# A change to a kernel

A Trainium2 kernel in raw Bass. Each change is traced through the code before it is run; then its result is given, and at the end why.

## The inputs

From the reference program:

~~~python
kernel_name = 'mk_cond_resid_d2_seqx_r8_54c99b'
~~~

The reference program's inputs, by name, type and shape:

~~~text
x: float32 [64, 32, 512]
itok_B_8_3872: int32 [64]
itok_B_2_6: int32 [64]
L0_cond_log_dt: float32 [32]
L0_cond_C: float32 [32, 64, 2]
L0_cond_log_A_real: float32 [32, 64]
L0_cond_A_imag: float32 [32, 64]
L0_cond_D: float32 [32]
L1_cond_W_gate: float32 [1376, 512]
L1_cond_W_up: float32 [1376, 512]
L1_cond_W_down: float32 [512, 1376]
L1_cond_A_gate: float32 [1, 16, 16, 512]
L1_cond_B_gate: float32 [1, 16, 1376, 16]
L1_cond_A_up: float32 [1, 16, 16, 512]
L1_cond_B_up: float32 [1, 16, 1376, 16]
L1_cond_A_down: float32 [1, 16, 16, 1376]
L1_cond_B_down: float32 [1, 16, 512, 16]
~~~

## The kernel

This version passes the check below. Parts that the changes do not touch are left out, as marked.

~~~python
from contextlib import ExitStack
import concourse.bass as bass
from concourse import mybir
F32 = mybir.dt.float32
F32R = mybir.dt.float32r
I32 = mybir.dt.int32
ALU = mybir.AluOpType
ACT = mybir.ActivationFunctionType
P = 128
NB, NH, NL = 64, 32, 512
KB = NL // P
NM = 64
NF = 1376
FB = -(-NF // P)
Q = 32
FLAST = NF - (FB - 1) * P
R = 16
BT = 4
NT = NB // BT
LR = BT * R
CH = [(0, 512), (512, 512), (1024, NF - 1024)]
NC = len(CH)
BLK = [(0, 4), (4, 4), (8, 3)]
WG = 2 * NF
BW = WG + NL
AW = KB * 2 * R + FB * R
DA_W = 288
DB_W = NL - DA_W
RC = 4
PAIRS = NH // 2
PA, PB = 32, 16
HG = 8
NG = NH // HG
LOG2E, LN2_HI = 1.4426950408889634, 0.693359375
LN2_LO = 0.6931471805599453 - LN2_HI
PI = 3.141592653589793
PI_HI = 3.140625
PI_LO = PI - PI_HI
MAGIC = 12582912.0
ABS_BITS = 0x7FFFFFFF
SCALE = 0.5
N_PRM = 6
def chunk_col(c, up):
    return 2 * CH[c][0] + up * CH[c][1]
def program(nc, xT, xr, wgu, wd, atab, btab, prm, lens, idx, out):
    top = ExitStack()
    with top:
        def sem(name):
            return top.enter_context(nc.semaphore(name))
        def sb(scope, name, shape, dt=F32):
            return scope.enter_context(nc.sbuf_tensor(name, shape, dt))
        xrow = nc.dram_tensor("xrow", (P, NL), F32, kind="Internal")
        hrow = nc.dram_tensor("hrow", (FB * P, P), F32, kind="Internal")
        kpad = nc.dram_tensor("kpad", (NH, P + NL), F32, kind="Internal")
# ... lines 55 to 64 left out
        with ExitStack() as pk:
# ... lines 66 to 71 left out
            small = sb(pk, "small", [P, 37, NH])
            lvec = sb(pk, "lvec", [P, PA + PB])
            sgn = sb(pk, "sgn", [P, 1])
            half_pi = sb(pk, "half_pi", [P, 1])
            prm_sb = sb(pk, "prm_sb", [P, N_PRM, NH])
        wd_hi = sb(top, "wd_hi", [P, FB, NL + LR], F32R)
        with ExitStack() as landing:
# ... lines 79 to 113 left out
        ps_g = [top.enter_context(nc.psum_tensor(f"ps_g{i}", [P, 512], F32)) for i in range(2)]
        ps_u = [top.enter_context(nc.psum_tensor(f"ps_u{i}", [P, 512], F32)) for i in range(2)]
        ps_da = top.enter_context(nc.psum_tensor("ps_da", [P, 512], F32))
        ps_db = top.enter_context(nc.psum_tensor("ps_db", [P, 512], F32))
        ps_x = [top.enter_context(nc.psum_tensor(f"ps_x{i}", [P, 512], F32)) for i in range(2)]
        ps_k = [ps_da, ps_db]
        ps_c = [ps_g[0], ps_g[1], ps_u[0], ps_u[1]]
        prm_in, len_in, idx_in = sem("prm_in"), sem("len_in"), sem("idx_in")
        x_in = [sem(f"x_in{g}") for g in range(NG)]
        consts, ident_s, amask_ok, amaskw_ok, amask_ps, amaskt_ok = (
            sem("consts"), sem("ident_s"), sem("amask_ok"), sem("amaskw_ok"), sem("amask_ps"), sem("amaskt_ok"))
        dar_ok = sem("dar_ok")
        phase_done, mask_done = sem("phase_done"), sem("mask_done")
        steps = sem("steps")
        scaled = sem("scaled")
        mag_done, trig_in, trig_done = sem("mag_done"), sem("trig_in"), sem("trig_done")
        ang_in, ang_out, tab_ready = sem("ang_in"), sem("ang_out"), sem("tab_ready")
        k_ps, k_ready, zero_out = sem("k_ps"), sem("k_ready"), sem("zero_out")
        k_out = [sem(f"k_out{g}") for g in range(NG)]
        toep_in = [sem(f"toep_in{i}") for i in range(RC)]
        um_in = [sem(f"um_in{i}") for i in range(RC)]
        conv_ps, x1_ok = sem("conv_ps"), sem("x1_ok")
        x0_hi, x0_lo, x0_sel = sem("x0_hi"), sem("x0_lo"), sem("x0_sel")
        a_in = sem("a_in")
        ag_ok = sem("ag_ok")
        b_in = [sem("b_in0"), sem("b_in1")]
        bd_in = sem("bd_in")
        b_hi, b_lo = sem("b_hi"), sem("b_lo")
        bd_hi, bd_lo = sem("bd_hi"), sem("bd_lo")
        ad_hi, ad_lo = sem("ad_hi"), sem("ad_lo")
        xt_ok, xhi_ok, xlo_ok = sem("xt_ok"), sem("xhi_ok"), sem("xlo_ok")
# ... lines 145 to 154 left out
        def wait(eng, s, v):
            if not isinstance(v, int) or v > 0:
                eng.wait_ge(s, v)
        def tiles(eng, body):
            body(0, 0, True, False)
            with eng.Fori(0, NT // 2 - 1) as a:
                body(a, 1, False, False)
                body(a + 1, 0, False, False)
            body(NT // 2 - 1, 1, False, True)
        def b_rows(slot):
            return slice(slot * LR, (slot + 1) * LR)
        def chunk_uses(a, q, c):
            return NC * a + (NC * q + c) // 2
# ... lines 168 to 177 left out
        NP_GU = KB * NC
        NP_POOL = NP_GU
        w_in = [sem(f"w_in{n}") for n in range(len(pieces))]
        w_top, w_rem_pool, w_rem_dve = sem("w_top"), sem("w_rem_pool"), sem("w_rem_dve")
        DT, NAR, DAR, DAI = 8, 9, 10, 11
        def taps_rows(g):
            return bass.AP(tensor=kpad, offset=g * HG * (P + NL) + P, ap=[[PB, PA], [P + NL, HG], [1, PB]])
        def shifted_taps(pair):
            return bass.AP(tensor=kpad, offset=pair * (2 * (P + NL)) + 1, ap=[[1, P], [P + NL, 2], [1, NL]])
        block = top.enter_context(nc.Block())
        @block.sync
        def _(sp):
            def load_piece(n):
                sp.dma_start(pieces[n][1], pieces[n][0]).then_inc(w_in[n], 16)
            def load_x(g, half):
                h0, nh = g * HG + half * (HG // 2), HG // 2
                w = KB * NB
                sp.dma_start(x[:, h0:h0 + nh, :, :].rearrange("p h k b -> p (h k b)"),
                             xT[:, h0 * w:(h0 + nh) * w]).then_inc(x_in[g], 16)
            def store_taps(g):
                sp.wait_ge(k_ready, g + 1)
                sp.dma_start(taps_rows(g), k_sb[:, g, :, :]).then_inc(k_out[g], 16)
            def load_toep(pair, slot, group):
                sp.wait_ge(k_out[group], 16)
                wait(sp, conv_ps, pair - RC + 1)
                sp.dma_start(toep[:, slot, :, :], shifted_taps(pair)).then_inc(toep_in[slot], 16)
            def load_um(pair, slot, first):
                if not first:
                    sp.wait_ge(conv_ps, pair - RC + 1)
                sp.dma_start(um[:, slot, :], xr[bass.ds(pair * P, P), :]).then_inc(um_in[slot], 16)
            def indices(a, q):
                return [sp.value_load(idx_sb[0:1, bass.ds((2 * a + q) * BT + b, 1)], min_val=0, max_val=15)
                        for b in range(BT)]
            def load_a(a, q, ids):
                wait(sp, ag_ok, 2 * a + q)
                wait(sp, ad_lo, 2 * a + q)
                for b in range(BT):
                    src = atab[bass.ds(ids[b], 1), :, :].rearrange("a p n -> (a p) n")
                    sp.dma_start(a_raw[:, b, :], src).then_inc(a_in, 16)
            sp.dma_start(prm_sb[:, :, :], prm.rearrange("p (a h) -> p a h", a=N_PRM)).then_inc(prm_in, 16)
            sp.dma_start(len_i[:, :], lens.partition_broadcast(P)).then_inc(len_in, 16)
            sp.dma_start(idx_sb[0:1, :], idx.partition_broadcast(1)).then_inc(idx_in, 16)
# ... lines 220 to 244 left out
            def load_b(a, q, c, ids):
                n = NC * (2 * a + q) + c
                wait(sp, b_lo, 2 * n - 2)
                slot, w = (NC * q + c) % 2, 2 * CH[c][1]
                for b in range(BT):
                    src = btab[bass.ds(ids[b], 1), :, chunk_col(c, 0):chunk_col(c, 0) + w].rearrange("a r n -> (a r) n")
                    sp.dma_start(b_raw[slot * LR + b * R:slot * LR + (b + 1) * R, 0:w], src).then_inc(b_in[slot], 16)
            def load_bd(a, q, ids):
                wait(sp, bd_lo, 2 * a + q)
                for b in range(BT):
                    src = btab[bass.ds(ids[b], 1), :, WG:BW].rearrange("a r n -> (a r) n")
                    sp.dma_start(bd_raw[b * R:(b + 1) * R, :], src).then_inc(bd_in, 16)
            def store_x(t):
                sp.wait_ge(xsq_ok, t + 1)
                for part in range(P // Q):
                    src = x_sq[part * Q:(part + 1) * Q, :].rearrange("q (k j p) -> q k j p", p=Q, k=KB)
                    into = bass.AP(tensor=xrow, offset=part * Q, ap=[[NL, Q], [P, KB], [Q * NL, P // Q], [1, Q]])
                    sp.dma_start(into, src).then_inc(xrow_out, 16)
            def load_y(t, slot):
                sp.wait_ge(xrow_out, 16 * (P // Q) * (t + 1))
                sp.dma_start(y_sb[:, slot, :], xrow.ap()[:, :]).then_inc(y_in, 16)
            def store(a, q):
                t = 2 * a + q
                sp.wait_ge(y_ok, 2 * t + 2)
                sp.dma_start(out[bass.ds(t * P, P), :], y_sb[:, q, :]).then_inc(y_out, 16)
# ... lines 270 to 282 left out
            def store_h(t, c):
                col, w = CH[c]
                sp.wait_ge(hsq_ok, NC * t + c)
                for part in range(P // Q):
                    rows = x_sq if c == 1 else h_sq
                    src = rows[part * Q:(part + 1) * Q, 0:w].rearrange("q (f t) -> q f t", t=Q)
                    into = bass.AP(tensor=hrow, offset=col * P + part * Q, ap=[[P, Q], [Q * P, w // Q], [1, Q]])
                    sp.dma_start(into, src).then_inc(h_out, 16)
            def load_h(t, c):
                f0, nf = BLK[c]
                full = nf if c < NC - 1 else nf - 1
                sp.wait_ge(h_out, 16 * (P // Q) * (NC * t + c))
                src = bass.AP(tensor=hrow, offset=f0 * P * P, ap=[[P, P], [P * P, full], [1, P]])
                sp.dma_start(h_raw[c % 2][:, 0:full, :], src).then_inc(h_in[c], 16)
                if full < nf:
                    sp.dma_start(h_raw[c % 2][0:FLAST, full, :],
                                 hrow.ap()[(f0 + full) * P:(f0 + full) * P + FLAST, :]).then_inc(h_in[c], 16)
# ... lines 300 to 328 left out
            sp.wait_ge(y_out, 16 * (NT + 1))
        @block.gpsimd
        def _(pool):
            nc.gpsimd.memset(zeros[:, :], 0.0).then_inc(consts, 1)
            nc.gpsimd.iota(lvec[:, 0:PA], pattern=[[PB, PA]], base=0, channel_multiplier=0,
                           allow_small_or_imprecise_dtypes=True).then_inc(consts, 1)
            nc.gpsimd.iota(lvec[:, PA:PA + PB], pattern=[[1, PB]], base=0, channel_multiplier=0,
                           allow_small_or_imprecise_dtypes=True).then_inc(consts, 1)
            nc.gpsimd.iota(lcol[:, :], pattern=[[P, KB]], base=0, channel_multiplier=1,
                           allow_small_or_imprecise_dtypes=True).then_inc(consts, 1)
            nc.gpsimd.memset(half_pi[:, :], PI / 2).then_inc(consts, 1)
            nc.gpsimd.memset(ident[:, :], 0.0).then_inc(ident_s, 1)
            pool.wait_ge(ident_s, 1)
            nc.gpsimd.affine_select(out=ident[:, :], in_=ident[:, :], compare_op=ALU.not_equal, fill=1.0, base=0,
                                    pattern=[[-1, P]], channel_multiplier=1).then_inc(ident_s, 1)
            nc.gpsimd.memset(amask[:, :], SCALE).then_inc(amask_ok, 1)
            pool.wait_ge(amask_ok, 1)
            for h in range(2):
                v = amask[h * LR:(h + 1) * LR, :]
                nc.gpsimd.affine_select(out=v, in_=v, compare_op=ALU.is_ge, fill=0.0, base=0,
                                        pattern=[[-R, BT]], channel_multiplier=1).then_inc(amask_ok, 1)
            pool.wait_ge(amask_ok, 3)
            for h in range(2):
                v = amask[h * LR:(h + 1) * LR, :]
                nc.gpsimd.affine_select(out=v, in_=v, compare_op=ALU.is_ge, fill=0.0, base=R - 1,
                                        pattern=[[R, BT]], channel_multiplier=-1).then_inc(amask_ok, 1)
            def rem_part(n):
                pool.wait_ge(w_top, n + 1)
                nc.gpsimd.tensor_tensor(pieces[n][3], pieces[n][1], pieces[n][2].bitcast(F32),
                                        ALU.subtract).then_inc(w_rem_pool, 1)
            def pack_a(t):
                src = a_raw[:, :, 0:KB * 2 * R].rearrange("p b (k r) -> p k b r", r=R)
                nc.gpsimd.tensor_copy(a_gu[:, :, :, :], src).then_inc(ag_ok, 1)
            pool.wait_ge(k_ready, NG)
            for n in range(2 * KB):
                rem_part(n)
            pool.wait_ge(a_in, 16 * BT)
            pack_a(0)
            for n in range(2 * KB, NP_POOL):
                rem_part(n)
            def body(a, q, first, last):
                if not last:
                    t = 2 * a + q + 1
                    pool.wait_ge(xsq_ok, t)
                    pool.wait_ge(xlo_ok, t)
                    pool.wait_ge(a_ps, t)
                    pool.wait_ge(a_in, 16 * BT * (t + 1))
                    pool.wait_ge(x1_ok, PAIRS)
                    nc.gpsimd.tensor_copy(xt[:, :, :].rearrange("p k (h b) -> p k h b", b=BT),
                                          x[:, :, :, bass.ds(t * BT, BT)].rearrange("p h k b -> p k h b")
                                          ).then_inc(xt_ok, 1)
                    pack_a(t)
            tiles(pool, body)
        @block.scalar
        def _(act):
            def top_part(n):
                act.wait_ge(w_in[n], 16)
                nc.scalar.copy(pieces[n][2], pieces[n][1]).then_inc(w_top, 1)
            def magnitudes(g):
                for h in range(g * HG, (g + 1) * HG):
                    ins = nc.scalar.activation(gg[:, g, h - g * HG, :], lvec[:, :], ACT.Exp, scale=small[:, DAR, h:h + 1])
                ins.then_inc(mag_done, 1)
            def trig(g):
                s = g % 2
                act.wait_ge(trig_in, g + 1)
                if g >= 2:
                    act.wait_ge(k_ps, g - 1)
                nc.scalar.activation(e1[0:NM, s, :, :], ab[0:NM, s, :, :], ACT.Sin, bias=half_pi[0:NM, :],
                                     scale=-1.0).then_inc(trig_done, 1)
                nc.scalar.activation(e1[NM:P, s, :, :], rr[NM:P, s, :, :], ACT.Sin).then_inc(trig_done, 1)
                nc.scalar.activation(e2[0:NM, s, :, :], rr[0:NM, s, :, 0:PA], ACT.Sin).then_inc(trig_done, 1)
                nc.scalar.activation(e2[NM:P, s, :, :], ab[NM:P, s, :, 0:PA], ACT.Sin, bias=half_pi[NM:P, :],
                                     scale=-1.0).then_inc(trig_done, 1)
            act.wait_ge(amask_ok, 5)
            nc.scalar.copy(amask_w[:, :, :], amask[0:LR, :].unsqueeze(1).broadcast_to([LR, NH, BT])).then_inc(amaskw_ok, 1)
            act.wait_ge(consts, 5)
            act.wait_ge(dar_ok, 1)
            magnitudes(0)
            act.wait_ge(ang_in, 1)
            nc.scalar.activation(small[:, 16, :], small[:, 14, :], ACT.Sin).then_inc(ang_out, 1)
            nc.scalar.activation(small[:, 17, :], small[:, 15, :], ACT.Sin, bias=half_pi[:, :],
                                 scale=-1.0).then_inc(ang_out, 1)
# ... lines 411 to 422 left out
            def x_hi_part(a, q, first):
                t = 2 * a + q
                act.wait_ge(xt_ok, t + 2)
                wait(act, u_ps, NC * t)
                nc.scalar.copy(x_hi[:, :, :], xt[:, :, :]).then_inc(xhi_ok, 1)
            def b_hi_part(a, q, c, up):
                n = NC * (2 * a + q) + c
                slot, w = (NC * q + c) % 2, CH[c][1]
                if up == 0:
                    act.wait_ge(b_in[slot], 16 * BT * (chunk_uses(a, q, c) + 1))
                wait(act, u_ps if up else g_ps, n)
                nc.scalar.copy(b_spl[b_rows(slot), up, 0:w], b_raw[b_rows(slot), up * w:(up + 1) * w]).then_inc(b_hi, 1)
# ... lines 435 to 437 left out
            def ht_hi_part(t, c):
                f0, nf = BLK[c]
                raw, full = h_raw[c % 2], nf if c < NC - 1 else nf - 1
                if c == 0:
                    act.wait_ge(h_in[c], 16 * t)
                    act.wait_ge(down_ps, t)
                else:
                    act.wait_ge(h_in[c], 16 * (1 + nf - full) * (t + 1))
                nc.scalar.copy(ht_hi[:, f0:f0 + full, :], raw[:, 0:full, :]).then_inc(hthi_ok, 1)
                if full < nf:
                    nc.scalar.copy(ht_hi[0:FLAST, f0 + full, :], raw[0:FLAST, full, :]).then_inc(hthi_ok, 1)
            def turned_hi_part(c):
                f0, nf = BLK[c]
                ps, full = ps_x[c // 2], nf if c < NC - 1 else nf - 1
                act.wait_ge(ht_ps, c + 1)
                nc.scalar.copy(ht_hi[:, f0:f0 + full, :],
                               ps[:, 0:full * P].rearrange("p (f t) -> p f t", t=P)).then_inc(hthi_ok, 1)
                if full < nf:
                    nc.scalar.copy(ht_hi[0:FLAST, f0 + full, :], ps[0:FLAST, full * P:nf * P]).then_inc(hthi_ok, 1)
            def body(a, q, first, last):
# ... lines 458 to 470 left out
                def silu(c):
                    n = NC * t + c
                    act.wait_ge(g_ps, n + 1)
                    if first and c == 1:
                        act.wait_ge(ht_ps, 1)
                    elif last and c == 2:
                        act.wait_ge(ht_ps, 2)
                    else:
                        wait(act, hsq_ok, n - 1)
                    s, w = (NC * q + c) % 2, CH[c][1]
                    nc.scalar.activation(h_act[:, 0:w], ps_g[s][:, 0:w], ACT.Silu).then_inc(silu_ok, 1)
# ... lines 482 to 511 left out
                else:
                    x_hi_part(na, nq, False)
                    b_hi_part(na, nq, 0, 0)
                    b_hi_part(na, nq, 0, 1)
                    ht_hi_part(t, 1)
            def td_hi_part(t):
                act.wait_ge(td_ps, t + 1)
                wait(act, y_ps, t)
                nc.scalar.copy(td_hi[:, :], ps_x[1][:, 0:P]).then_inc(tdhi_ok, 1)
# ... lines 521 to 529 left out
        def _(dve):
            count = [0]
            def chain(ins, now, beside=None, i=0):
                count[0] += 1
                ins.then_inc(steps, 1)
                mine = count[0]
                if beside is not None:
                    beside(i)
                if now:
                    dve.wait_ge(steps, mine)
            def behind(done, back):
                if len(done) >= back:
                    dve.wait_ge(steps, done[-back])
            def side(ins, done):
                count[0] += 1
                ins.then_inc(steps, 1)
                done.append(count[0])
            def step(ins, now=True):
                chain(ins, now)
            def sm(i, n=1):
                return small[:, i:i + n, :]
            V = nc.vector
            def exp_parts(src, at, n, beside=None):
                def step(ins, i):
                    chain(ins, True, beside, i)
                q_, s_, r_, k_ = sm(at, n), sm(at + n, n), sm(at + 2 * n, n), sm(at + 3 * n, n)
                step(V.tensor_scalar(r_, src, 88.0, -87.0, ALU.min, ALU.max), 0)
                step(V.tensor_scalar(s_, r_, LOG2E, MAGIC + 127.0, ALU.mult, ALU.add), 1)
                step(V.tensor_scalar(k_, s_, MAGIC + 127.0, None, ALU.subtract), 2)
                step(V.tensor_scalar(s_.bitcast(I32), s_.bitcast(I32), 23, None, ALU.logical_shift_left), 3)
                step(V.scalar_tensor_tensor(out=r_, in0=k_, scalar=-LN2_HI, in1=r_, op0=ALU.mult, op1=ALU.add), 4)
                step(V.scalar_tensor_tensor(out=r_, in0=k_, scalar=-LN2_LO, in1=r_, op0=ALU.mult, op1=ALU.add), 5)
                step(V.tensor_scalar(q_, r_, 1 / 5040, None, ALU.mult), 6)
                for i, c in enumerate((1 / 720, 1 / 120, 1 / 24, 1 / 6, 1 / 2, 1.0), 7):
                    step(V.scalar_tensor_tensor(out=q_, in0=q_, scalar=c, in1=r_, op0=ALU.add, op1=ALU.mult), i)
                return q_, s_
            half_done, residue_done = [], []
            def stt(o, i, i0, s, i1, op0, op1):
                step(V.scalar_tensor_tensor(out=sm(o), in0=sm(i0), scalar=s, in1=i1, op0=op0, op1=op1))
            step(V.memset(sgn[0:NM, :], 1.0), False)
            step(V.memset(sgn[NM:P, :], -1.0), False)
            prm_ = lambda i, n=1: prm_sb[:, i:i + n, :]
            dve.wait_ge(prm_in, 16)
            AI2, C1AI, C0AI, N2, WR, WI, U = 22, 23, 24, 25, 26, 27, 28
            def mode_step(i):
                C0, C1, AI = prm_(3), prm_(4), prm_(2)
                ops = (lambda: V.tensor_tensor(sm(AI2), AI, AI, ALU.mult),
                       lambda: V.tensor_tensor(sm(C1AI), C1, AI, ALU.mult),
                       lambda: V.tensor_tensor(sm(C0AI), C0, AI, ALU.mult))
                if i < len(ops):
                    side(ops[i](), residue_done)
            def residue_step(i):
                C0, C1 = prm_(3), prm_(4)
                ops = (lambda: V.tensor_tensor(sm(N2), sm(NAR), sm(NAR), ALU.mult),
                       lambda: V.tensor_tensor(sm(WR), C0, sm(NAR), ALU.mult),
                       lambda: V.tensor_tensor(sm(N2), sm(N2), sm(AI2), ALU.add),
                       lambda: V.tensor_tensor(sm(WI), C1, sm(NAR), ALU.mult),
                       lambda: V.reciprocal(sm(N2), sm(N2)),
                       lambda: V.tensor_tensor(sm(WR), sm(C1AI), sm(WR), ALU.subtract),
                       lambda: V.scalar_tensor_tensor(out=sm(WI), in0=sm(WI), scalar=-1.0, in1=sm(C0AI), op0=ALU.mult,
                                                      op1=ALU.subtract),
                       lambda: V.tensor_tensor(sm(WR), sm(WR), sm(N2), ALU.mult),
                       lambda: V.tensor_tensor(sm(WI), sm(WI), sm(N2), ALU.mult),
                       lambda: V.tensor_scalar(sm(U), sm(WR), sgn[:, :], 2.0, ALU.mult, ALU.mult),
                       lambda: V.tensor_scalar(sm(U + 1), sm(WI), sgn[:, :], -2.0, ALU.mult, ALU.mult),
                       lambda: V.tensor_scalar(sm(U + 2), sm(WI), -2.0, None, ALU.mult),
                       lambda: V.tensor_scalar(sm(U + 3), sm(WR), -2.0, None, ALU.mult))
                if i < len(ops):
                    behind(residue_done, 2)
                    side(ops[i](), residue_done)
            q_, s_ = exp_parts(prm_(0, 2), 0, 2, mode_step)
            step(V.scalar_tensor_tensor(out=sm(8, 2), in0=q_, scalar=1.0, in1=s_, op0=ALU.add, op1=ALU.mult))
            V.scalar_tensor_tensor(out=sm(DAR), in0=sm(NAR), scalar=-1.0, in1=sm(DT), op0=ALU.mult,
                                   op1=ALU.mult).then_inc(dar_ok, 1)
            step(V.tensor_tensor(sm(DAI), prm_(2), sm(DT), ALU.mult))
            dve.wait_ge(consts, 5)
            def phase_step(g, i):
                s = g % 2
                hs = slice(g * HG, (g + 1) * HG)
                shape = [P, HG, PA + PB]
                t_, r_, a_ = th[:, s], rr[:, s], ab[:, s]
                if i > 0:
                    dve.wait_ge(phase_done, 5 * g + i)
                if i == 0:
                    ins = V.tensor_tensor(r_, small[:, DAI, hs].unsqueeze(2).broadcast_to(shape),
                                          lvec[:, :].unsqueeze(1).broadcast_to(shape), ALU.mult)
                elif i == 1:
                    ins = V.tensor_scalar(t_, r_, 1 / PI, MAGIC, ALU.mult, ALU.add)
                elif i == 2:
                    ins = V.tensor_scalar(a_, t_, MAGIC, None, ALU.subtract)
                elif i == 3:
                    ins = V.scalar_tensor_tensor(out=r_, in0=a_, scalar=-PI_HI, in1=r_, op0=ALU.mult, op1=ALU.add)
                elif i == 4:
                    ins = V.scalar_tensor_tensor(out=r_, in0=a_, scalar=-PI_LO, in1=r_, op0=ALU.mult, op1=ALU.add)
                else:
                    ins = V.tensor_scalar(a_.bitcast(I32), r_.bitcast(I32), ABS_BITS, None, ALU.bitwise_and)
                ins.then_inc(phase_done if i < 5 else trig_in, 1)
            def phases(g, first=0):
                for i in range(first, 6):
                    phase_step(g, i)
            def length_mask_step(i):
                if i == 0:
                    dve.wait_ge(len_in, 16)
                    V.tensor_copy(len_f[:, :], len_i[:, :]).then_inc(mask_done, 1)
                elif i <= KB:
                    if i == 1:
                        dve.wait_ge(mask_done, 1)
                    V.tensor_scalar(lmask[:, i - 1, :], len_f[:, :], lcol[:, i - 1:i], None,
                                    ALU.is_gt).then_inc(mask_done, 1)
            def half_step(i):
                behind(half_done, 1)
                ops = (lambda: V.tensor_scalar(sm(12), sm(DAI), 0.5, None, ALU.mult),
                       lambda: V.tensor_scalar(sm(13), sm(12), 1 / PI, MAGIC, ALU.mult, ALU.add),
                       lambda: V.tensor_scalar(sm(13), sm(13), MAGIC, None, ALU.subtract),
                       lambda: V.scalar_tensor_tensor(out=sm(14), in0=sm(13), scalar=-PI_HI, in1=sm(12), op0=ALU.mult,
                                                      op1=ALU.add),
                       lambda: V.scalar_tensor_tensor(out=sm(14), in0=sm(13), scalar=-PI_LO, in1=sm(14), op0=ALU.mult,
                                                      op1=ALU.add))
                if i < len(ops):
                    side(ops[i](), half_done)
                else:
                    V.tensor_scalar(sm(15).bitcast(I32), sm(14).bitcast(I32), ABS_BITS, None,
                                    ALU.bitwise_and).then_inc(ang_in, 1)
            def beside(i):
                if i < 6:
                    half_step(i)
                    phase_step(0, i)
                else:
                    residue_step(2 * i - 12)
                    residue_step(2 * i - 11)
            dve.wait_ge(dar_ok, 1)
            q_, s_ = exp_parts(sm(DAR), 0, 1, beside)
            SI, CO, EM, S2, C2, SC, XR, YI, PROD = 16, 17, 4, 19, 18, 21, 5, 6, 32
            dve.wait_ge(steps, count[0])
            dve.wait_ge(ang_out, 2)
            e1_0, e2_0, g_0 = e1[:, 0], e2[:, 0], gg[:, 0]
            def signs(i):
                dve.wait_ge(mag_done, 1)
                V.scalar_tensor_tensor(out=g_0.bitcast(I32), in0=th[:, 0].bitcast(I32), scalar=31, in1=g_0.bitcast(I32),
                                       op0=ALU.logical_shift_left, op1=ALU.bitwise_xor).then_inc(scaled, 1)
            def scaled_e1(i):
                dve.wait_ge(trig_done, 2)
                dve.wait_ge(scaled, 1)
                V.tensor_tensor(e1_0, e1_0, g_0, ALU.mult).then_inc(tab_ready, 1)
            def scaled_e2(i):
                dve.wait_ge(trig_done, 4)
                V.tensor_tensor(e2_0, e2_0, g_0[:, :, 0:PA], ALU.mult).then_inc(scaled, 1)
            step(V.tensor_tensor(sm(EM), q_, s_, ALU.mult), False)
            step(V.tensor_tensor(sm(S2), sm(SI), sm(SI), ALU.mult), False)
            chain(V.tensor_tensor(sm(SC), sm(SI), sm(CO), ALU.mult), True, signs)
            step(V.scalar_tensor_tensor(out=sm(EM), in0=s_, scalar=-1.0, in1=sm(EM), op0=ALU.add, op1=ALU.add), False)
            step(V.tensor_scalar(sm(C2), sm(S2), -2.0, 1.0, ALU.mult, ALU.add), False)
            step(V.tensor_scalar(sm(SC), sm(SC), 2.0, None, ALU.mult))
            step(V.tensor_tensor(sm(XR), sm(C2), sm(EM), ALU.mult), False)
            chain(V.scalar_tensor_tensor(out=sm(YI), in0=sm(EM), scalar=1.0, in1=sm(SC), op0=ALU.add, op1=ALU.mult),
                  True, scaled_e1)
            chain(V.scalar_tensor_tensor(out=sm(XR), in0=sm(S2), scalar=-2.0, in1=sm(XR), op0=ALU.mult, op1=ALU.add),
                  True, scaled_e2)
            step(V.tensor_tensor(sm(PROD, 4).rearrange("p (g c) h -> p g c h", g=2),
                                 sm(XR, 2).unsqueeze(1).broadcast_to([P, 2, 2, NH]),
                                 sm(U, 4).rearrange("p (g c) h -> p g c h", g=2), ALU.mult))
            products = sm(PROD, 4).rearrange("p (g c) h -> p g c h", g=2)
            step(V.tensor_tensor(sm(25, 2), products[:, :, 0, :], products[:, :, 1, :], ALU.add))
            def taps(g):
                dve.wait_ge(k_ps, g + 1)
                step(V.tensor_copy(k_sb[:, g, :, :], ps_k[g % 2][0:PA, 0:HG * PB].rearrange("a (h b) -> a h b", b=PB)))
                V.scalar_tensor_tensor(out=k_sb[0:1, g, :, 0], in0=k_sb[0:1, g, :, 0], scalar=1.0,
                                       in1=prm_sb[0:1, 5, g * HG:(g + 1) * HG], op0=ALU.add,
                                       op1=ALU.add).then_inc(k_ready, 1)
            def tables(g):
                s = g % 2
                hs = slice(g * HG, (g + 1) * HG)
                t_, g_, c1, c2 = th[:, s], gg[:, g], e1[:, s], e2[:, s]
                pr = small[:, 25, hs].unsqueeze(2).broadcast_to([P, HG, PA])
                pi_ = small[:, 26, hs].unsqueeze(2).broadcast_to([P, HG, PA])
                if g == 0:
                    step(V.tensor_tensor(ab[:, 0, :, 0:PA], c1[:, :, 0:PA], pr, ALU.mult), False)
                    dve.wait_ge(scaled, 2)
                    step(V.tensor_tensor(c2, c2, pi_, ALU.mult))
                    V.tensor_tensor(c2, c2, ab[:, 0, :, 0:PA], ALU.add).then_inc(tab_ready, 1)
                    return
                dve.wait_ge(mag_done, g + 1)
                step(V.scalar_tensor_tensor(out=g_.bitcast(I32), in0=t_.bitcast(I32), scalar=31, in1=g_.bitcast(I32),
                                            op0=ALU.logical_shift_left, op1=ALU.bitwise_xor))
                dve.wait_ge(trig_done, 4 * g + 4)
                w_ = ab[:, s, :, 0:PA]
                step(V.tensor_tensor(w_, c1[:, :, 0:PA], pr, ALU.mult), False)
                step(V.tensor_tensor(c2, c2, pi_, ALU.mult))
                step(V.tensor_tensor(c2, c2, w_, ALU.add))
                V.tensor_tensor(c2, c2, g_[:, :, 0:PA], ALU.mult).then_inc(tab_ready, 1)
                V.tensor_tensor(c1[:, :, PA:], c1[:, :, PA:], g_[:, :, PA:], ALU.mult).then_inc(tab_ready, 1)
            def add_conv(pair):
                dve.wait_ge(conv_ps, pair + 1)
                dve.wait_ge(x_in[2 * pair // HG], 32)
                V.copy_predicated(x[:, 2 * pair:2 * pair + 2, :, :].rearrange("p h k b -> p h (k b)"),
                                  lmask[:, :, :].rearrange("p k b -> p (k b)").unsqueeze(1).broadcast_to([P, 2, KB * NB]),
                                  ps_c[pair % RC][:, :].rearrange("p (h n) -> p h n", h=2)).then_inc(x1_ok, 1)
            def select_conv(pair, b0, b1):
                dve.wait_ge(conv_ps, pair + 1)
                dve.wait_ge(x_in[2 * pair // HG], 32)
                return V.copy_predicated(
                    x[:, 2 * pair:2 * pair + 2, :, b0:b1],
                    lmask[:, :, b0:b1].unsqueeze(1).broadcast_to([P, 2, KB, b1 - b0]),
                    ps_c[pair % RC][:, :].rearrange("p (h k b) -> p h k b", h=2, k=KB)[:, :, :, b0:b1])
            def rem_part(n):
                dve.wait_ge(w_top, n + 1)
                V.tensor_tensor(pieces[n][3], pieces[n][1], pieces[n][2].bitcast(F32),
                                ALU.subtract).then_inc(w_rem_dve, 1)
            def take_x(h0, h1):
                return V.tensor_copy(xt[:, :, h0 * BT:h1 * BT].rearrange("p k (h b) -> p k h b", b=BT),
                                     x[:, h0:h1, :, 0:BT].rearrange("p h k b -> p k h b"))
# ... lines 741 to 748 left out
            taps(1)
            dve.wait_ge(amask_ok, 5)
            dve.wait_ge(amask_ps, 1)
            V.tensor_copy(amask_t[:, :], ps_x[1][:, 0:LR]).then_inc(amaskt_ok, 1)
# ... lines 753 to 761 left out
            def x_lo_part(a, q, first):
                t = 2 * a + q
                dve.wait_ge(xhi_ok, t + 1)
                V.tensor_tensor(x_lo[:, :, :], xt[:, :, :], x_hi[:, :, :].bitcast(F32),
                                ALU.subtract).then_inc(xlo_ok, 1)
            def square_x(t):
                wait(dve, y_in, 16 * t)
                wait(dve, y_out, 16 * (t - 1))
                wait(dve, h_out, 16 * (P // Q) * (NC * (t - 1) + 1))
                V.transpose(x_sq[:, :], xt[:, :, :].rearrange("p k t -> p (k t)")).then_inc(xsq_ok, 1)
            def b_lo_part(a, q, c, up):
                n = NC * (2 * a + q) + c
                slot, w = (NC * q + c) % 2, CH[c][1]
                dve.wait_ge(b_hi, 2 * n + up + 1)
                V.tensor_tensor(b_spl[b_rows(1 - slot), up, 0:w], b_raw[b_rows(slot), up * w:(up + 1) * w],
                                b_spl[b_rows(slot), up, 0:w].bitcast(F32), ALU.subtract).then_inc(b_lo, 1)
            def td_lo_part(t):
                dve.wait_ge(tdhi_ok, t + 1)
                V.tensor_tensor(td_lo[:, :], ps_x[1][:, 0:P], td_hi[:, :].bitcast(F32), ALU.subtract).then_inc(tdlo_ok, 1)
            def finish(t, slot):
                dve.wait_ge(y_ps, t + 1)
                dve.wait_ge(y_in, 16 * t + 16)
                V.tensor_tensor(y_sb[:, slot, 0:DA_W], y_sb[:, slot, 0:DA_W], ps_da[:, 0:DA_W], ALU.add).then_inc(y_ok, 1)
                V.tensor_tensor(y_sb[:, slot, DA_W:NL], y_sb[:, slot, DA_W:NL], ps_db[:, 0:DB_W], ALU.add).then_inc(y_ok, 1)
            def ht_lo_part(t, c, turned=False):
                f0, nf = BLK[c]
                full = nf if c < NC - 1 else nf - 1
                raw = ps_x[c // 2][:, :].rearrange("p (f t) -> p f t", t=P) if turned else h_raw[c % 2]
                dve.wait_ge(hthi_ok, (NC + 1) * t + c + 1 + (c == NC - 1))
                V.tensor_tensor(ht_lo[:, f0:f0 + full, :], raw[:, 0:full, :], ht_hi[:, f0:f0 + full, :].bitcast(F32),
                                ALU.subtract).then_inc(htlo_ok, 1)
                if full < nf:
                    V.tensor_tensor(ht_lo[0:FLAST, f0 + full, :], raw[0:FLAST, full, :],
                                    ht_hi[0:FLAST, f0 + full, :].bitcast(F32), ALU.subtract).then_inc(htlo_ok, 1)
            def td_m_part(t):
                dve.wait_ge(ad_ps, t + 1)
                wait(dve, td_ps, t)
                both = lambda v: v.unsqueeze(1).broadcast_to([P, 2, LR])
                V.tensor_tensor(td_m[:, :, :], both(ps_db[:, DB_W:DB_W + LR]), both(amask_t[:, :]),
                                ALU.mult).then_inc(td_ok, 1)
            def body(a, q, first, last):
# ... lines 803 to 809 left out
                for up in range(2):
                    rows = slice(up * LR, (up + 1) * LR)
                    src = t_m[rows, :, :].rearrange("p h b -> p (h b)")
                    for half in range(2):
                        V.tensor_tensor(t_lo[half * LR:(half + 1) * LR, up, :], src, t_hi[rows, up, :].bitcast(F32),
                                        ALU.subtract).then_inc(tlo_ok, 1)
                if first:
                    rem_part(NP_GU)
# ... lines 818 to 820 left out
                def gated(c):
                    n = NC * t + c
                    s, w = (NC * q + c) % 2, CH[c][1]
                    dve.wait_ge(silu_ok, n + 1)
                    dve.wait_ge(u_ps, n + 1)
                    V.tensor_tensor(h_act[:, 0:w], h_act[:, 0:w], ps_u[s][:, 0:w], ALU.mult).then_inc(act_ok, 1)
                def square_h(c):
                    n = NC * t + c
                    dve.wait_ge(act_ok, n + 1)
                    if c == 1:
                        dve.wait_ge(xrow_out, 16 * (P // Q) * (t + 1))
                    else:
                        wait(dve, h_out, 16 * (P // Q) * (n - 1 - c // 2))
                        wait(dve, htlo_ok, (NC + 1) * t + c // 2)
                    V.transpose((x_sq if c == 1 else h_sq)[:, 0:CH[c][1]], h_act[:, 0:CH[c][1]]).then_inc(hsq_ok, 1)
# ... lines 836 to 844 left out
                cols = lambda w: w[:, :, NL:NL + LR].rearrange("p f (b r) -> p f b r", r=R)
                V.tensor_tensor(cols(wd_lo), ad, cols(wd_hi).bitcast(F32), ALU.subtract).then_inc(ad_lo, 1)
                if first:
                    rem_part(NP_GU + 2)
# ... lines 849 to 860 left out
                V.tensor_tensor(bd_spl[LR:P, :], bd_raw[:, :], bd_spl[0:LR, :].bitcast(F32),
                                ALU.subtract).then_inc(bd_lo, 1)
                if first:
                    rem_part(NP_GU + 3)
# ... lines 865 to 882 left out
            def first_x_lo(h0, h1):
                cols = slice(h0 * BT, h1 * BT)
                return V.tensor_tensor(x_lo[:, :, cols], xt[:, :, cols], x_hi[:, :, cols].bitcast(F32),
                                       ALU.subtract)
# ... lines 887 to 903 left out
        def _(pe):
            T = nc.tensor
            def taps(g):
                s = g % 2
                pe.wait_ge(tab_ready, 2 * g + 2)
                if g >= 2:
                    pe.wait_ge(k_ready, g - 1)
                for h in range(HG):
                    last = T.matmul(ps_k[s][0:PA, h * PB:(h + 1) * PB], e2[:, s, h, :], e1[:, s, h, PA:PA + PB],
                                    start=True, stop=True)
                last.then_inc(k_ps, 1)
            def conv(pair):
                slot = pair % RC
                pe.wait_ge(toep_in[slot], 16 * (pair // RC) + 16)
                pe.wait_ge(um_in[slot], 16 * (pair // RC) + 16)
                wait(pe, x1_ok, pair - RC + 1)
                for h in range(2):
                    at = h * KB * NB
                    for d in range(KB):
                        v = um[:, slot, h * KB * NB:h * KB * NB + (KB - d) * NB]
                        last = T.matmul(ps_c[slot][:, at + d * NB:at + KB * NB], toep[:, slot, h, d * P:(d + 1) * P],
                                        v, start=(d == 0), stop=(d == KB - 1))
                last.then_inc(conv_ps, 1)
# ... lines 927 to 940 left out
            def lora_a(t):
                pe.wait_ge(ag_ok, t + 1)
                pe.wait_ge(xt_ok, t + 2)
                wait(pe, tm_ok, t)
                for kb in range(KB):
                    w = a_gu[:, 2 * kb:2 * kb + 2, :, :].rearrange("p g b r -> p (g b r)")
                    ins = T.matmul(ps_x[0][:, 0:P], w, xt[:, kb, :], start=(kb == 0), stop=(kb == KB - 1))
                ins.then_inc(a_ps, 1)
            def down(f, bank):
                rows = P if f < FB - 1 else FLAST
                ps, c0, c1 = ((ps_da, 0, DA_W), (ps_db, DA_W, NL + LR))[bank]
                for hs, ws in ((ht_hi, wd_hi), (ht_hi, wd_lo), (ht_lo, wd_hi)):
                    ins = T.matmul(ps[:, 0:c1 - c0], hs[0:rows, f, :], ws[0:rows, f, c0:c1],
                                   start=(f == 0 and hs is ht_hi and ws is wd_hi),
                                   stop=(bank == 1 and f == FB - 1 and hs is ht_lo))
                return ins
            def down_chunk(c):
                for f in range(BLK[c][0], BLK[c][0] + BLK[c][1]):
                    for bank in range(2):
                        down(f, bank)
            def down_rest(t):
                pe.wait_ge(w_rem_dve, len(pieces) - NP_POOL)
                pe.wait_ge(htlo_ok, (NC + 1) * t + 2)
                down_chunk(1)
                pe.wait_ge(htlo_ok, (NC + 1) * (t + 1))
                for f in range(BLK[2][0], FB):
                    ins = down(f, 1)
                ins.then_inc(ad_ps, 1)
                for f in range(BLK[2][0], FB):
                    ins = down(f, 0)
                ins.then_inc(down_ps, 1)
# ... lines 972 to 990 left out
                def lora(c, up):
                    n = NC * t + c
                    s, w = (NC * q + c) % 2, CH[c][1]
                    ps = (ps_u if up else ps_g)[s]
                    if c == 0 and not up:
                        pe.wait_ge(tlo_ok, 4 * t + 4)
                    pe.wait_ge(b_lo, 2 * n + up + 1)
                    T.matmul(ps[:, 0:w], t_hi[:, up, :], b_spl[:, up, 0:w], start=False, stop=False)
                    T.matmul(ps[:, 0:w], t_lo[:, up, :], b_spl[:, up, 0:w], start=False,
                             stop=True).then_inc(u_ps if up else g_ps, 1)
                def transpose_act(c):
                    f0, nf = BLK[c]
                    pe.wait_ge(act_ok, NC * t + c + 1)
                    for f in range(nf):
                        rows = P if f0 + f < FB - 1 else FLAST
                        ins = T.transpose(ps_x[c // 2][0:rows, f * P:(f + 1) * P], h_act[:, f * P:f * P + rows],
                                          ident[:, :])
                    ins.then_inc(ht_ps, 1)
# ... lines 1009 to 1043 left out
            def transpose_td(t):
                pe.wait_ge(td_ok, t + 1)
                T.transpose(ps_x[1][:, 0:P], td_m[:, :, :].rearrange("p a r -> p (a r)"), ident[:, :]).then_inc(td_ps, 1)
            def down_lora(t):
                pe.wait_ge(tdlo_ok, t + 1)
                pe.wait_ge(bd_lo, t + 1)
                for ts, end in ((td_hi, False), (td_lo, True)):
                    T.matmul(ps_da[:, 0:DA_W], ts[:, :], bd_spl[:, 0:DA_W], start=False, stop=end)
                    ins = T.matmul(ps_db[:, 0:DB_W], ts[:, :], bd_spl[:, DA_W:NL], start=False, stop=end,
                                   skip_group_check=True)
                ins.then_inc(y_ps, 1)
# ... lines 1055 to 1057 left out
def kernel(x, itok_B_8_3872, itok_B_2_6, L0_cond_log_dt, L0_cond_C, L0_cond_log_A_real, L0_cond_A_imag, L0_cond_D,
# ... lines 1059 to 1065 left out
    def interleave(g, u):
        return np.concatenate([m[..., s:s + w] for s, w in CH for m in (g, u)], axis=-1)
# ... lines 1068 to 1080 left out
    C = np.asarray(L0_cond_C)
# ... lines 1082 to 1090 left out
    ins = [nc.dram_tensor(k, v.shape, mybir.dt.from_np(v.dtype), kind="ExternalInput").ap() for k, v in arrays.items()]
    out = nc.dram_tensor("out", (NT * P, NL), F32, kind="ExternalOutput").ap()
# ... lines 1093 to 1097 left out
~~~

## The check

Each version is built for the chip and then run in the instruction-level simulator with its race detector on. The run must end, and the outputs must be finite and agree with the reference within bounds. A version can fail by a data race, a semaphore race, a deadlock, NaN or inf, wrong values, a read of memory that it has not written, or a refusal by the build. The simulator fills memory that was never written with NaN and refuses most reads of bytes that still belong to an earlier tile. The race detector takes semaphore waits and drains, with what follows from them, as order. Queue order serves between TensorE's matmuls and transposes, except in the row-tile case below; on another engine it does not order a compute instruction's write after an earlier compute instruction's read, whatever the distance. It also counts as data races, when nothing orders them, two engines on one PSUM bank and 32-partition quadrant, reads included; two matmuls from different row tiles of one tiling mode into one bank and quadrant; and two Pool instructions in which different Q7 cores both read or both write the same 16 partitions, the cores being counted from each operand's start partition. A wait on an engine's compute instruction covers its earlier compute instructions. Most reads of SBUF or PSUM bytes last written under another tensor's name are refused, padding included.

## Change 1, to the kernel above

~~~diff
--- before.py
+++ after.py
@@ -126,6 +126,7 @@
         phase_done, mask_done = sem("phase_done"), sem("mask_done")
         steps = sem("steps")
         scaled = sem("scaled")
+        residue, residue_ok, inverse_ok = sem("residue"), sem("residue_ok"), sem("inverse_ok")
         mag_done, trig_in, trig_done = sem("mag_done"), sem("trig_in"), sem("trig_done")
         ang_in, ang_out, tab_ready = sem("ang_in"), sem("ang_out"), sem("tab_ready")
         k_ps, k_ready, zero_out = sem("k_ps"), sem("k_ready"), sem("zero_out")
@@ -352,6 +353,33 @@
                 v = amask[h * LR:(h + 1) * LR, :]
                 nc.gpsimd.affine_select(out=v, in_=v, compare_op=ALU.is_ge, fill=0.0, base=R - 1,
                                         pattern=[[R, BT]], channel_multiplier=-1).then_inc(amask_ok, 1)
+            G = nc.gpsimd
+            sm = lambda i: small[:, i, :]
+            C0, C1, AI = prm_sb[:, 3, :], prm_sb[:, 4, :], prm_sb[:, 2, :]
+            AI2, C1AI, C0AI, N2, WR, WI, U = 22, 23, 24, 25, 26, 27, 28
+            G.memset(sgn[0:NM, :], 1.0).then_inc(residue, 1)
+            G.memset(sgn[NM:P, :], -1.0).then_inc(residue, 1)
+            pool.wait_ge(prm_in, 16)
+            G.tensor_tensor(sm(AI2), AI, AI, ALU.mult).then_inc(residue, 1)
+            G.tensor_tensor(sm(C1AI), C1, AI, ALU.mult).then_inc(residue, 1)
+            G.tensor_tensor(sm(C0AI), C0, AI, ALU.mult).then_inc(residue, 1)
+            pool.wait_ge(dar_ok, 1)
+            G.tensor_tensor(sm(N2), sm(NAR), sm(NAR), ALU.mult).then_inc(residue, 1)
+            G.tensor_tensor(sm(WR), C0, sm(NAR), ALU.mult).then_inc(residue, 1)
+            G.tensor_tensor(sm(WI), C1, sm(NAR), ALU.mult).then_inc(residue, 1)
+            pool.wait_ge(residue, 8)
+            G.tensor_tensor(sm(N2), sm(N2), sm(AI2), ALU.add).then_inc(residue, 1)
+            G.tensor_tensor(sm(WR), sm(C1AI), sm(WR), ALU.subtract).then_inc(residue, 1)
+            G.tensor_tensor(sm(WI), sm(WI), sm(C0AI), ALU.add).then_inc(residue, 1)
+            pool.wait_ge(residue, 11)
+            pool.wait_ge(inverse_ok, 1)
+            G.tensor_tensor(sm(WR), sm(WR), sm(N2), ALU.mult).then_inc(residue, 1)
+            G.tensor_tensor(sm(WI), sm(WI), sm(N2), ALU.mult).then_inc(residue, 1)
+            pool.wait_ge(residue, 13)
+            G.tensor_scalar(sm(U), sm(WR), sgn[:, :], 2.0, ALU.mult, ALU.mult).then_inc(residue_ok, 1)
+            G.tensor_scalar(sm(U + 1), sm(WI), sgn[:, :], 2.0, ALU.mult, ALU.mult).then_inc(residue_ok, 1)
+            G.tensor_scalar(sm(U + 2), sm(WI), 2.0, None, ALU.mult).then_inc(residue_ok, 1)
+            G.tensor_scalar(sm(U + 3), sm(WR), -2.0, None, ALU.mult).then_inc(residue_ok, 1)
             def rem_part(n):
                 pool.wait_ge(w_top, n + 1)
                 nc.gpsimd.tensor_tensor(pieces[n][3], pieces[n][1], pieces[n][2].bitcast(F32),
@@ -563,41 +591,13 @@
                 for i, c in enumerate((1 / 720, 1 / 120, 1 / 24, 1 / 6, 1 / 2, 1.0), 7):
                     step(V.scalar_tensor_tensor(out=q_, in0=q_, scalar=c, in1=r_, op0=ALU.add, op1=ALU.mult), i)
                 return q_, s_
-            half_done, residue_done = [], []
+            half_done = []
             def stt(o, i, i0, s, i1, op0, op1):
                 step(V.scalar_tensor_tensor(out=sm(o), in0=sm(i0), scalar=s, in1=i1, op0=op0, op1=op1))
-            step(V.memset(sgn[0:NM, :], 1.0), False)
-            step(V.memset(sgn[NM:P, :], -1.0), False)
             prm_ = lambda i, n=1: prm_sb[:, i:i + n, :]
             dve.wait_ge(prm_in, 16)
-            AI2, C1AI, C0AI, N2, WR, WI, U = 22, 23, 24, 25, 26, 27, 28
-            def mode_step(i):
-                C0, C1, AI = prm_(3), prm_(4), prm_(2)
-                ops = (lambda: V.tensor_tensor(sm(AI2), AI, AI, ALU.mult),
-                       lambda: V.tensor_tensor(sm(C1AI), C1, AI, ALU.mult),
-                       lambda: V.tensor_tensor(sm(C0AI), C0, AI, ALU.mult))
-                if i < len(ops):
-                    side(ops[i](), residue_done)
-            def residue_step(i):
-                C0, C1 = prm_(3), prm_(4)
-                ops = (lambda: V.tensor_tensor(sm(N2), sm(NAR), sm(NAR), ALU.mult),
-                       lambda: V.tensor_tensor(sm(WR), C0, sm(NAR), ALU.mult),
-                       lambda: V.tensor_tensor(sm(N2), sm(N2), sm(AI2), ALU.add),
-                       lambda: V.tensor_tensor(sm(WI), C1, sm(NAR), ALU.mult),
-                       lambda: V.reciprocal(sm(N2), sm(N2)),
-                       lambda: V.tensor_tensor(sm(WR), sm(C1AI), sm(WR), ALU.subtract),
-                       lambda: V.scalar_tensor_tensor(out=sm(WI), in0=sm(WI), scalar=-1.0, in1=sm(C0AI), op0=ALU.mult,
-                                                      op1=ALU.subtract),
-                       lambda: V.tensor_tensor(sm(WR), sm(WR), sm(N2), ALU.mult),
-                       lambda: V.tensor_tensor(sm(WI), sm(WI), sm(N2), ALU.mult),
-                       lambda: V.tensor_scalar(sm(U), sm(WR), sgn[:, :], 2.0, ALU.mult, ALU.mult),
-                       lambda: V.tensor_scalar(sm(U + 1), sm(WI), sgn[:, :], -2.0, ALU.mult, ALU.mult),
-                       lambda: V.tensor_scalar(sm(U + 2), sm(WI), -2.0, None, ALU.mult),
-                       lambda: V.tensor_scalar(sm(U + 3), sm(WR), -2.0, None, ALU.mult))
-                if i < len(ops):
-                    behind(residue_done, 2)
-                    side(ops[i](), residue_done)
-            q_, s_ = exp_parts(prm_(0, 2), 0, 2, mode_step)
+            U = 28
+            q_, s_ = exp_parts(prm_(0, 2), 0, 2)
             step(V.scalar_tensor_tensor(out=sm(8, 2), in0=q_, scalar=1.0, in1=s_, op0=ALU.add, op1=ALU.mult))
             V.scalar_tensor_tensor(out=sm(DAR), in0=sm(NAR), scalar=-1.0, in1=sm(DT), op0=ALU.mult,
                                    op1=ALU.mult).then_inc(dar_ok, 1)
@@ -654,9 +654,9 @@
                 if i < 6:
                     half_step(i)
                     phase_step(0, i)
-                else:
-                    residue_step(2 * i - 12)
-                    residue_step(2 * i - 11)
+                elif i == 8:
+                    dve.wait_ge(residue, 9)
+                    V.reciprocal(sm(25), sm(25)).then_inc(inverse_ok, 1)
             dve.wait_ge(dar_ok, 1)
             q_, s_ = exp_parts(sm(DAR), 0, 1, beside)
             SI, CO, EM, S2, C2, SC, XR, YI, PROD = 16, 17, 4, 19, 18, 21, 5, 6, 32
@@ -685,6 +685,7 @@
                   True, scaled_e1)
             chain(V.scalar_tensor_tensor(out=sm(XR), in0=sm(S2), scalar=-2.0, in1=sm(XR), op0=ALU.mult, op1=ALU.add),
                   True, scaled_e2)
+            dve.wait_ge(residue_ok, 4)
             step(V.tensor_tensor(sm(PROD, 4).rearrange("p (g c) h -> p g c h", g=2),
                                  sm(XR, 2).unsqueeze(1).broadcast_to([P, 2, 2, NH]),
                                  sm(U, 4).rearrange("p (g c) h -> p g c h", g=2), ALU.mult))
~~~

### Trace

1. Hunks.
- Hunk 1: new semaphores `residue`, `residue_ok`, `inverse_ok`.
- Hunk 2: Pool gains two `sgn` memsets and the residue chain. It reads `prm_sb` rows 2 to 4 and `small` row 9 (NAR), and writes `small` rows 22 to 31. It waits on `prm_in`, `dar_ok`, `residue`, `inverse_ok`.
- Hunk 3: VectorE loses the `sgn` memsets, `mode_step`, `residue_step` and their `behind(residue_done, 2)` waits on `steps`.
- Hunk 4: `beside(8)` does `dve.wait_ge(residue, 9)` and the reciprocal of row 25, then increments `inverse_ok`.
- Hunk 5: `dve.wait_ge(residue_ok, 4)` before the PROD product.

2. Values of `residue`, every increment coming from Pool:
- memsets: 1, 2.
- AI2, C1AI, C0AI: 3, 4, 5.
- `N2=NAR*NAR`, `WR=C0*NAR`, `WI=C1*NAR`: 6, 7, 8.
- `wait_ge(residue, 8)`, then `N2+=AI2` 9, `WR=C1AI-WR` 10, `WI+=C0AI` 11.
- `wait_ge(residue, 11)` and `inverse_ok`, then `WR*=N2` 12, `WI*=N2` 13.
- `wait_ge(residue, 13)`, then four writes that bring `residue_ok` to 4.
Each Pool wait equals the total issued before it: 8, 11, 13.

3. Reads after writes inside Pool. The second group reads rows 22 to 27, all written at counts 3 to 8 and covered by the wait for 8. The third group reads WR and WI (10, 11) after the wait for 11. The U group reads WR, WI (12, 13) and `sgn` (1, 2) after the wait for 13. Within each group the outputs are distinct rows, and no instruction reads another's output.

4. Does `dve.wait_ge(residue, 9)` name one increment? Pool issues increments 9, 10 and 11 with no wait between them, so could 10 or 11 supply the ninth count? The Trainium skill, "GPSIMD Engine Reference", states that an instruction completes only when all eight cores are done, and that each core takes the next instruction after finishing its own share of the present one. All three instructions span partitions 0 to 127, so each core finishes `N2+=AI2` before it starts `WR=C1AI-WR`. The later one cannot complete on all cores first. The check also counts a wait on an engine's compute instruction as covering its earlier compute instructions. Count 9 therefore means N2 has landed.

5. Row 25 across engines, in order:
- Pool writes it at 6 and 9.
- VectorE waits for 9, reads and rewrites it with the reciprocal, and increments `inverse_ok`.
- Pool reads it at 12 and 13 after `pool.wait_ge(inverse_ok, 1)`.
- Between 9 and that wait Pool runs only 10 and 11, on rows 26, 23, 27, 24.
- VectorE later overwrites rows 25 and 26 with `sm(25, 2)`. Pool's last reads of row 25 (count 13) and row 26 (the `U + 3` write, the fourth `residue_ok`) precede this through `dve.wait_ge(residue_ok, 4)`.
The reciprocal no longer increments `steps`. Its write is still ordered before the later overwrite, by way of `inverse_ok` and then `residue_ok`.

6. Pool's read of NAR, row 9. The writer is `step(V.scalar_tensor_tensor(out=sm(8, 2), ...))`, which waits on `steps`. The DAR instruction follows it and increments `dar_ok`, so `pool.wait_ge(dar_ok, 1)` covers the write. Does VectorE overwrite row 9 later? The second `exp_parts(sm(DAR), 0, 1)` uses rows 0 to 3. EM, XR, YI are 4, 5, 6; `half_step` uses 12 to 15; S2, C2, SC are 19, 18, 21; PROD is 32 to 35. None is row 9, and none falls in 22 to 31. The first `exp_parts` uses rows 0 to 7, and ScalarE writes 16 and 17. `prm_sb` is read after `pool.wait_ge(prm_in, 16)`, the full count of its single DMA.

7. The Q7 core rule. The page cited in step 4 warns that consecutive Pool instructions are no barrier between cores, and the check counts cores from each operand's start partition.
- `memset(sgn[0:NM])` starts at 0 and writes partitions 0 to 63 with cores 0 to 3.
- `memset(sgn[NM:P])` starts at 64 and writes 64 to 127, counted as cores 0 to 3. It is disjoint from the first memset.
- Just before it stand the last two `affine_select` instructions. The one on `amask[64:128]` also starts at 64, with the same counting. The one on `amask[0:64]` touches other partitions.
- The next Pool write is AI2 into `small[:, 22, :]` from partition 0, which puts partitions 64 to 127 on cores 4 to 7. Only `pool.wait_ge(prm_in, 16)` lies between it and the second memset.
Is this two cores writing the same 16 partitions? The partitions coincide, but the bytes belong to different tensors, `sgn` against `small` and `amask`. The hazard that page describes is stale data between cores on shared bytes. The check's wording speaks only of partitions, so a broader reading would flag this pair. That reading stays as the open risk. For the bytes of `sgn` themselves, the write on cores 0 to 3 and the read on cores 4 to 7 are separated by the waits for 8, 11 and 13.

8. Deadlock? Pool needs `dar_ok`, which VectorE issues after `prm_in` alone. VectorE needs `consts` at 5, incremented before the new Pool block. `residue` reaches 9 with only `prm_in` and `dar_ok`. `beside` is called for i = 0 to 12, so i = 8 occurs once and `inverse_ok` reaches 1. `residue_ok` reaches 4 before `pool.wait_ge(k_ready, NG)`, and `k_ready` comes from VectorE after PROD. `amask_ok` reaches 5 ahead of the block. No cycle forms.

9. Arithmetic. Old: `WI = -(C1*NAR) - C0AI`, then times N2. New: `WI' = C1*NAR + C0AI = -WI`.
- U+1: old `WI*sgn*(-2)`, new `WI'*sgn*2`, equal.
- U+2: old `WI*(-2)`, new `WI'*2`, equal.
- WR, U and U+3 keep their formulas.
Negation is exact, so the values match.

10. Removed waits. `behind(residue_done, 2)` waited on `steps` only for residue rows. The `count[0]` values are recomputed as the code is traced, and each chain step with `now` true still waits on its own count. `dve.wait_ge(steps, count[0])` remains. `phase_step(0, 5)` ends on `trig_in`, and later `steps` waits on VectorE cover it.

11. Legality. All new Pool operands are fp32 in SBUF, none in PSUM. The `[P, NH]` views start at partition 0. On a `tensor_scalar` on Pool with a `[P, 1]` pointer scalar plus an immediate, the Trainium skill does not say; this is a small build risk. No allocation grows. `small`, `sgn` and `prm_sb` are declared in the scope `pk`, which closes, so later tensors may share their bytes. Pool's last accesses are covered by `residue_ok` at 4, ahead of `tab_ready`, `k_ps` and `k_ready`. The allocation that reuses the bytes, `wd_hi` right after `pk` closes, is printed; the calls that write it lie in lines left out.

12. Weighing. No fault is certain on any schedule. The counts agree, no cycle forms, and the signs cancel. The riskiest new access is Pool's read of `sgn[:, :]` on partitions 64 to 127, written under a different core count, and `pool.wait_ge(residue, 13)` closes it. Next is the exchange on row 25, closed by `residue` 9, `inverse_ok` 1 and `residue_ok` 4. The remaining risks, in order, are a partition-wide reading of the core rule, then a refusal of the pointer scalar on Pool. The forecast is a pass.

Verdict before the run: it passes the check (chance of passing: 77 in 100).

### Result

The version failed with a data race.

~~~text
RaceCondition: Serialization hazard (Pool instruction with Q7 core 0 reading SBUF partitions 64-79 then Pool instruction with Q7 core 4 reading SBUF partitions 64-79): the earlier instruction is Pool instruction #17 and engine Pool is only synchronized with Pool instructions through #15 when the current instruction issues; two Q7 cores both reading, or both writing, the same 16 SBUF partitions at the same time can corrupt data and hang the Pool engine (seen on trn2 hardware). Make the Pool engine wait for the earlier instruction's completion before it issues the current one.
Earlier instruction:
I-999 :  PL TensorScalarAffineSelect out=[dt.float32@amask_set+256:[[4, 64], [1, 4]]] in=[R[Pool_zero], dt.float32@amask_set+256:[[4, 64], [1, 4]]] base=15 pattern=[[16, 4]] channel_multiplier=-1 compare_op=AluOpType.is_ge fill_value=nan  update:S[amask_ok]++1
Current instruction:
I-1003 :  PL TensorTensor wait:S[prm_in]>=16 out=[dt.float32@small_set+704:[[1184, 128], [1, 32]]] in=[dt.float32@prm_sb_set+64:[[192, 128], [1, 32]], dt.float32@prm_sb_set+64:[[192, 128], [1, 32]]] op=AluOpType.mult  update:S[residue]++1
~~~

## Trying a fix

Step 7 found this kind of fault and left it open. I-999 is its `affine_select` on `amask[64:128]`, Pool #17; I-1003 is the AI2 product, with Pool synchronized only through #15. The second `sgn` memset slips likewise; waiting for its count, 2, covers both.

~~~diff
--- before.py
+++ after.py
@@ -361,4 +361,5 @@
             G.memset(sgn[NM:P, :], -1.0).then_inc(residue, 1)
             pool.wait_ge(prm_in, 16)
+            pool.wait_ge(residue, 2)
             G.tensor_tensor(sm(AI2), AI, AI, ALU.mult).then_inc(residue, 1)
             G.tensor_tensor(sm(C1AI), C1, AI, ALU.mult).then_inc(residue, 1)
~~~

Count 2 comes from the second `sgn` memset, and a wait on it covers the `affine_select` instructions before it, so AI2 meets no core mapping still in flight. Every later new Pool operand starts at partition 0. No count changes, no bytes are added, and both counted increments precede the wait, so it cannot deadlock. A fault elsewhere, such as reuse of `pk` bytes in left-out lines, could still show, but seems unlikely. Chance of passing: 88 in 100.

The patched version passed the check.

The run confirms that `pool.wait_ge(residue, 2)` alone is enough in the check: the wait on the second memset covers the earlier `affine_select`. The patched version was not run on a chip. It cures the fault with a real completion wait and gives up only the overlap of AI2, and of the Pool work behind it, with the work before it. A wait for `amask_ok` at 5 in the same place would leave the memset and AI2 pair unordered.

## Why change 1 failed

The check states the rule: different Q7 cores, counted from each operand's start partition, may not both read, or both write, the same 16 partitions without order, whatever the tensor. In the passing kernel the next Pool work followed `pool.wait_ge(k_ready, NG)`, which descends from `act.wait_ge(amask_ok, 5)` through `mag_done`, `tab_ready` and `k_ps`.

The message reports that this can corrupt data and hang the Pool engine, as seen on trn2.

The trace in hindsight. Step 7 asked about the writes of the second `sgn` memset and AI2: "The partitions coincide, but the bytes belong to different tensors". It favoured a rule that needs shared bytes, although it noted that the check's wording speaks only of partitions, and kept that reading as the open risk. The wording also includes two reads, but the step tested writes alone and never paired the read of `amask[64:128]` with the read of `AI`. So it found the kind of fault, but not the pair that the message names. The code showed the gap: Pool's last wait on `amask_ok` is for 3 of 5 increments, and the new block stands before `pool.wait_ge(k_ready, NG)`.

Step 8's "`amask_ok` reaches 5 ahead of the block" holds for issue order only. Step 12's "No fault is certain on any schedule" is false, since no semaphore orders the pair. Its "riskiest new access", the read of `sgn[:, :]`, was ordered by the wait for 13; the fault was the partition-wide reading that it listed only among the remaining risks. Step 11 is loose: the `tab_ready` increment of `scaled_e1` precedes `dve.wait_ge(residue_ok, 4)`.

The pointer scalar on Pool, step 11's build risk, stays in the patched version and builds.

To carry over. When Pool instructions are inserted before or after others whose operands start at a different partition, such as 64 against 0, list the cores per 16 partitions for reads and for writes, across tensors. For each pair in which different cores both read, or both write, the same 16 partitions, find the completion waits, on Pool itself or through other engines, that order it. Check whether the insertion lands ahead of the wait that used to give that order.
